# A change to a kernel

A Trainium2 kernel in raw Bass. Each change is traced through the code before it is run; then its result is given, and at the end why.

## The inputs

From the reference program:

~~~python
kernel_name = 'mk_gnn_ffn_d1_gnn_r8_331f6f'
~~~

The reference program's inputs, by name, type and shape:

~~~text
x: float32 [1250, 512]
src: int32 [21250]
dst: int32 [21250]
L0_gnn_W1: float32 [512, 2048]
L0_gnn_b1: float32 [2048]
L0_gnn_W2: float32 [2048, 512]
L0_gnn_b2: float32 [512]
L0_ffn_wg: float32 [512, 16]
L0_ffn_w0: float32 [16, 512, 1024]
L0_ffn_w1: float32 [16, 512, 1024]
L0_ffn_wo: float32 [16, 1024, 512]
~~~

## The kernel

This version passes the check below. Parts that the changes do not touch are left out, as marked.

~~~python
from contextlib import ExitStack
import concourse.bass as bass
from concourse import mybir
F32 = mybir.dt.float32
F32R = mybir.dt.float32r
F16 = mybir.dt.float16
BF16 = mybir.dt.bfloat16
I32 = mybir.dt.int32
ALU = mybir.AluOpType
ACT = mybir.ActivationFunctionType
AX_X = mybir.AxisListType.X
P = 128
# ... lines 13 to 15 left out
SLOTS = 224
SB = SLOTS - P
NO_NODE = 1300
def gnn_moe_kernel(nc, x, src, dst, W1, b1, W2, b2, wg, w0, w1, wo, out):
    N, D = x.shape
    H = W1.shape[1]
    NE = src.shape[0]
    X, _, M = w0.shape
    NT = -(-N // P)
    NP = NT * P
    LAST = N - (NT - 1) * P
    KT, HT, MT = D // P, H // P, M // P
    G = D // GROUP
    ET = -(-NE // P)
# ... lines 30 to 32 left out
    U = 4
    OH_RING = 2
    MAXG = -(-ET // U)
    FIRSTS, GROUPS = ET, MAXG + 1
    EC = ET + 2 * U
    BMAX = (2 * N + X * SLOTS) // SLOTS
# ... lines 39 to 41 left out
    ZC = 256
    NZ = NP // ZC
    HQ = 2
# ... lines 45 to 50 left out
    y_rows = nc.dram_tensor("y_rows", [BMAX * SLOTS, D], F32).ap()
    with ExitStack() as ctx:
        def sb(name, shape, dt=F32):
            return ctx.enter_context(nc.sbuf_tensor(name, shape, dt))
        def sem(name):
            return ctx.enter_context(nc.semaphore(name))
# ... lines 57 to 59 left out
        def at(name, offset, shape, dt=F32):
            return nc.alloc_sbuf_tensor_at(name, shape, dt, offset=arena_base + offset)
# ... lines 62 to 99 left out
        xt = at("xt", 51200, [P, NT, D])
# ... lines 101 to 105 left out
        LW = NT * X
        gate = at("gate", 71680, [P, 9, LW])
        btab = at("btab", 79360, [1, 32, X])
        btab2 = at("btab2", 101376, [1, 32, X])
        etab = at("etab", 81408, [P, X, X])
# ... lines 111 to 131 stand in the diff
        assert NZ * ZC == NP and MT * P == 2 * 512 and KT * 512 == (MT // 2) * D
        ident = sb("ident", [P, P])
# ... lines 134 to 151 left out
        dinv = sb("dinv", [P, NT])
# ... lines 153 to 159 left out
        c16 = sb("c16", [P, LW])
        valid = sb("valid", [P, NT])
        tok = sb("tok", [P, NT])
# ... lines 163 to 173 stand in the diff
        tops = sb("tops", [P, 8, NT])
        bidx = sb("bidx", [P, 32])
        block_expert = sb("block_expert", [1, 34], I32)
# ... lines 177 to 182 stand in the diff
        held = sb("held", [P, 3])
        idx_now = sb("idx_now", [P, 2], I32)
        ps = ctx.enter_context(nc.psum_tensor("ps", [P, 8, 512], F32))
        consts = sem("consts")
# ... lines 187 to 225 left out
        z_ps = sem("z_ps")
        z_relu = sem("z_relu")
        z_round = sem("z_round")
        z_done = sem("z_done")
        y_ps = sem("y_ps")
        y_done = sem("y_done")
        y_round = sem("y_round")
        y_split = sem("y_split")
        o_ps = sem("o_ps")
# ... lines 235 to 246 left out
        blocks_ready, tokens_known = sem("blocks_ready"), sem("tokens_known")
        place_ready, slots_ps, rows_known = sem("place_ready"), sem("slots_ps"), sem("rows_known")
        idx_ready = sem("idx_ready")
# ... lines 250 to 261 stand in the diff
        h_split = sem("h_split")
        yb_ps = sem("yb_ps")
        yb_done = sem("yb_done")
        st_ya, st_yb = sem("st_ya"), sem("st_yb")
        low_got, low_added = sem("low_got"), sem("low_added")
# ... lines 267 to 269 left out
        HM = M // 2
        def columns(w, half):
# ... lines 272 to 296 stand in the diff
                                     max_val=(NT - 1) * MAXG * GROUPS * FIRSTS + MAXG * FIRSTS + ET - 1)
            return word % FIRSTS, word // FIRSTS % GROUPS, word // (FIRSTS * GROUPS)
        def edge_column(first, i, j, n=1):
            return nc.s_assert_within(first + i * U + j, 0, EC - n,
                                      skip_runtime_bounds_check_because="the last group ends at EC or before")
        block = ctx.enter_context(nc.Block())
        @block.sync
        def _(sp):
            sp.wait_ge(edge_pad, 1)
# ... lines 306 to 324 left out
            sp.wait_ge(xs_made, NT)
            load_group(0)
            with sp.Fori(0, HG - 1) as g:
                sp.wait_ge(w1_rest, g + 1)
                sp.wait_ge(w2_rest, g + 1)
                load_group(g + 1)
            def reload(t):
                n = P if t < NT - 1 else LAST
                sp.dma_start(x_re[0:n, t % 4, :], x[t * P:t * P + n, :]).then_inc(ld_xre[t % 4], 16)
            sp.wait_ge(y_split, NT)
# ... lines 335 to 367 stand in the diff
                sp.dma_start(out[t * P:t * P + n, :], xt[0:n, t, :]).then_inc(st_out, 16)
            sp.wait_ge(st_out, 16 * NT)
        @block.gpsimd
        def _(pool):
            g = nc.gpsimd
            g.memset(erow[:, :, :], NO_NODE).then_inc(edge_pad, 1)
            g.memset(ident[:, :], 0.0).then_inc(consts, 1)
            g.memset(upper[:, :], 1.0).then_inc(consts, 1)
            pool.wait_ge(consts, 2)
            g.affine_select(out=ident[:, :], in_=ident[:, :], compare_op=ALU.not_equal, fill=1.0, base=0,
                            pattern=[[-1, P]], channel_multiplier=1).then_inc(consts, 1)
            g.affine_select(out=upper[:, :], in_=upper[:, :], compare_op=ALU.is_ge, fill=0.0, base=-1,
                            pattern=[[1, P]], channel_multiplier=-1).then_inc(consts, 1)
# ... lines 381 to 396 left out
            g.iota(bidx[:, :], pattern=[[1, 32]], base=0, channel_multiplier=0,
                   allow_small_or_imprecise_dtypes=True).then_inc(consts, 1)
            pool.wait_ge(consts, 17)
            g.affine_select(out=valid[:, :], in_=valid[:, :], compare_op=ALU.is_ge, fill=0.0, base=N - 1,
                            pattern=[[-P, NT]], channel_multiplier=-1).then_inc(consts, 1)
            pool.wait_ge(consts, CONSTS)
            def rsqrt(n, where, value, width):
                pool.wait_ge(rsqrt_in, n)
                g.tensor_tensor(where, value, minus_half[:, 0:width], ALU.pow).then_inc(rsqrt_out, 1)
            g.iota(tok[:, :], pattern=[[P, NT]], base=0, channel_multiplier=1,
# ... lines 407 to 420 stand in the diff
            g.memset(yacc[:, :, :], 0.0).then_inc(yacc_zero, 1)
            for t in range(NT):
# ... lines 423 to 426 left out
            def fetch(b):
                pool.wait_ge(g_trans, b + 1)
                g.tensor_copy(idx_now[:, 0:1], idx_all[:, 0, bass.ds(b, 1)]).then_inc(idx_ready, 1)
                g.tensor_copy(idx_now[0:SB, 1:2], idx_all[0:SB, 1, bass.ds(b, 1)]).then_inc(idx_ready, 1)
                pool.wait_ge(idx_ready, b * 2 + 2)
                hold(0)
                g.indirect_dma_start(out=grow[:, 0, :], out_offset=None, in_=xn_rows,
# ... lines 434 to 485 stand in the diff
                g.indirect_dma_start(out=ygath[0:n, t, :], out_offset=None, in_=y_rows,
                                     in_offset=bass.IndirectOffsetOnAxis(ap=sloti[0:n, 1, t:t + 1], axis=0)).then_inc(high_got[t], 16)
        @block.scalar
        def _(act):
# ... lines 490 to 552 left out
            def hidden(g, c):
                for h in range(HQ):
# ... lines 555 to 560 left out
                    s.activation(z_r[:, c % 2, h, :], z_f[:, h, :], ACT.Copy).then_inc(z_round, 1)
            act.wait_ge(ld_small, 48)
            with act.Fori(0, HG - 1) as g:
                take_b1(g)
                for c in range(NZ):
                    hidden(g, c)
# ... lines 567 to 577 stand in the diff
                    s.activation(y_r[:, t, :], yacc[:, t, :], ACT.Copy, scale=dinv[:, t:t + 1]).then_inc(y_round, 1)
            hidden(HG - 1, 0)
# ... lines 580 to 583 left out
            for t in range(NT + 4):
                if t < NT:
                    act.wait_ge(o_read, t + 1)
                    s.activation(sq[:, t % 2, :], zn[:, t % 2, :], ACT.Square).then_inc(sq_out, 1)
                if t >= 4:
# ... lines 589 to 633 stand in the diff
            steps = [0]
            def then(ins):
                steps[0] += 1
                ins.then_inc(dve, 1)
                v.wait_ge(dve, steps[0])
# ... lines 639 to 641 left out
            V.memset(zero_row[:, :], 0.0).then_inc(zero_set, 1)
# ... lines 643 to 649 stand in the diff
            v.wait_ge(edge_rows, 1)
            for q in range(2):
                V.tensor_reduce(spans[:, 0, q:q + 1], erowf[:, 2 + q, :], AX_X, ALU.min)
                then(V.tensor_reduce(spans[:, 1, q:q + 1], erowf[:, 2 + q, :], AX_X, ALU.max))
            v.wait_ge(consts, TABLE_CONSTS)
# ... lines 655 to 657 left out
            V.tensor_tensor(rel[:, 0:2, :], rel[:, 0:2, :], rel[:, 2:4, :], ALU.mult).then_inc(rel_ready, 1)
# ... lines 659 to 847 left out
            V.tensor_tensor(tops[:, 2, :], tops[:, 1, :], tops[:, 0, :], ALU.subtract).then_inc(exp_in, 1)
            then(V.tensor_tensor(gate[:, 6, :], gate[:, 4, :], gate[:, 5, :], ALU.add))
            V.tensor_tensor(routed[:, 0:LW].rearrange("p (t e) -> p t e", e=X), g3(6), over(valid[:, :]), ALU.mult).then_inc(routes, 1)
            v.wait_ge(exp_out, 1)
            then(V.tensor_scalar(tops[:, 4, :], tops[:, 3, :], 1.0, None, ALU.add))
            then(V.reciprocal(tops[:, 5, :], tops[:, 4, :]))
            then(V.tensor_tensor(tops[:, 6, :], tops[:, 5, :], tops[:, 3, :], ALU.mult))
# ... lines 855 to 874 stand in the diff
                                 part[:, 1, :, :].unsqueeze(3).broadcast_to([P, 2, NT, 32]), ALU.is_equal))
            V.tensor_tensor(blocks_of, blocks_of, tok[:, :].unsqueeze(1).unsqueeze(3).broadcast_to([P, 2, NT, 32]), ALU.mult)
            for k in range(2):
                for t in range(NT):
                    V.tensor_scalar(oh_place[:, k * NT + t, :], place[:, :], part[:, 2, k, t:t + 1], None,
                                    ALU.is_equal).then_inc(place_ready, 1)
            v.wait_ge(slots_ps, 1)
# ... lines 882 to 905 stand in the diff
            V.tensor_tensor(part[:, 1, 1, :], slotf[:, 0, :], slotf[:, 1, :], ALU.max)
            for k in range(2):
                V.tensor_tensor(part[:, 2, 0, :], tops[:, 5, :], part[:, 0, k, :], ALU.mult)
                then(V.tensor_tensor(part[:, 2, 1, :], tops[:, 6, :], part[:, 0, 1 - k, :], ALU.mult))
# ... lines 910 to 963 stand in the diff
                v.wait_ge(high_got[t], 16)
                V.scalar_tensor_tensor(xt[0:n, t, :], ygath[0:n, t, :], weight[0:n, 1, t:t + 1], xt[0:n, t, :], ALU.mult,
                                       ALU.add).then_inc(comb, 1)
        @block.tensor
        def _(pe):
            T = nc.tensor
            pe.wait_ge(consts, TABLE_CONSTS)
            pe.wait_ge(edge_rows, 1)
            for q in range(4):
                last = T.transpose(ps[:, 0, q * P:(q + 1) * P], erowf[:, q, :], ident[:, :])
# ... lines 974 to 978 left out
            for j, (c, rhs) in enumerate(((1, ident), (2, ident), (2, upper))):
                last = T.matmul(ps[0:1, 1, 16 * j:16 * j + NT], span_c[0:NT, c:c + 1], rhs[0:NT, 0:NT],
# ... lines 981 to 983 left out
            def count_edges(par, g, start):
                for j in range(U):
                    if j % 2 == 0:
                        pe.wait_ge(oh_ready, g * 2 + (j // 2 + 1))
                    for q, (lo, w) in enumerate(CCH):
                        last = T.matmul(ps[:, 3 * par + q, 0:w], oh_dst[:, bass.ds(g % OH_RING * (U * P) + j * P, P)],
# ... lines 990 to 1132 left out
            for j in range(2 * NT):
                pe.wait_ge(place_ready, j + 1)
                T.matmul(ps[:, 7, 0:32], oh_place[:, j, 0:P], oh_block[:, j, :], start=j == 0, stop=j == 2 * NT - 1)
                last = T.matmul(ps[0:SB, 1, 0:32], oh_place[:, j, P:SLOTS], oh_block[:, j, :], start=j == 0, stop=j == 2 * NT - 1)
            last.then_inc(slots_ps, 1)
            def turn_rows(b):
                pe.wait_ge(gath_a, b * 16 + 16)
                for k in range(KT):
                    T.transpose(ps[:, 0, k * P:(k + 1) * P], grow[:, 0, k * P:(k + 1) * P], ident[:, :])
                pe.wait_ge(gath_b, b * 16 + 16)
                for k in range(KT):
# ... lines 1144 to 1198 stand in the diff
    import numpy as np
    import concourse.bacc as bacc
# ... lines 1201 to 1211 left out
~~~

## The check

Each version is built for the chip and then run in the instruction-level simulator with its race detector on. The run must end, and the outputs must be finite and agree with the reference within bounds. A version can fail by a data race, a semaphore race, a deadlock, NaN or inf, wrong values, a read of memory that it has not written, or a refusal by the build. The simulator fills memory that was never written with NaN and refuses most reads of bytes that still belong to an earlier tile.

## Change 1, to the kernel above

~~~diff
--- before.py
+++ after.py
@@ -111,21 +111,21 @@
         oh_place = at("oh_place", 90112, [P, 2 * NT, SLOTS], F16)
         oh_block = at("oh_block", 99072, [P, 2 * NT, 32], F16)
         w_r = at("w_r", 0, [P, 3, 2, KT * 512], F32R)
+        w_top = at("w_top", 0, [P, 3, 2, 2 * KT * 512], BF16)
         w_l = at("w_l", 105472, [P, 3, 2, KT * 512], BF16)
-        w_b = at("w_b", 130048, [P, 2, 2, KT * 512], BF16)
-        raw = at("raw", 146432, [P, 3, KT * 512])
+        raw = [at(f"raw{i}", offset, [P, KT * 512])
+               for i, offset in enumerate((146432, 154624, 162816, 130048, 138240, 71680))]
         xT_r = at("xT_r", 171008, [P, KT, SLOTS], F32R)
+        xT_top = at("xT_top", 171008, [P, KT, 2 * SLOTS], BF16)
+        xT_l = at("xT_l", 85760, [P, KT, SLOTS], BF16)
         hT_r = at("hT_r", 174592, [P, MT, SLOTS], F32R)
+        hT_top = at("hT_top", 174592, [P, MT, 2 * SLOTS], BF16)
         hT_l = at("hT_l", 181760, [P, MT, SLOTS], F32R)
-        hT_b = at("hT_b", 188928, [P, MT, SLOTS], BF16)
-        sil = at("sil", 92160, [P, 2, SLOTS])
-        h_f = at("h_f", 93952, [P, 2, SLOTS])
+        h_f = at("h_f", 188928, [P, 2, 2, SLOTS])
+        sil = at("sil", 92160, [P, 2, 2, SLOTS])
         grow = at("grow", 95744, [P, 2, D])
         ysb = at("ysb", 99840, [P, 2, D])
-        xT_b = at("xT_b", 83968, [P, KT, SLOTS], BF16)
-        xT_l = at("xT_l", 85760, [P, KT, SLOTS], BF16)
-        low_a = at("low_a", 71680, [P, 6, D])
-        low_b = at("low_b", 87552, [P, 2, D])
+        low = at("low", 146432, [P, NT, D])
         ygath = at("ygath", 0, [P, NT, D])
         z_b = sb("z_b", [P, 2, HQ, ZC], BF16)
         z_f = sb("z_f", [P, 2, ZC])
@@ -163,11 +163,9 @@
         routed = sb("routed", [P, (NT + 1) * X], F16)
         upper_h = sb("upper_h", [P, P], F16)
         ones_h = sb("ones_h", [P, P], F16)
-        before = sb("before", [P, X, X])
         place = sb("place", [P, SLOTS], F16)
         part = sb("part", [P, 3, 2, NT])
         weight = sb("weight", [P, 2, NT])
-        low_c = sb("low_c", [P, 2, D])
         rt = sb("rt", [P, 10, X])
         slotf = sb("slotf", [P, 2, NT])
         sloti = sb("sloti", [P, 2, NT], I32)
@@ -177,6 +175,9 @@
         bef = sb("bef", [1, 34])
         block_tokens = sb("block_tokens", [1, 32], I32)
         tokens_f = sb("tokens_f", [1, 32])
+        over_f = sb("over_f", [1, 3, 32])
+        ends_f = sb("ends_f", [1, 4])
+        width_ends = sb("width_ends", [1, 4], I32)
         idx_all = sb("idx_all", [P, 2, NIDX], I32)
         credit = sb("credit", [P, 16])
         table_load = sb("table_load", [P, 1])
@@ -250,12 +251,12 @@
         gath_a, gath_b = sem("gath_a"), sem("gath_b")
         g_trans = sem("g_trans")
         xT_done = sem("xT_done")
-        ld_raw = [sem(f"ld_raw{i}") for i in range(3)]
-        first_made = sem("first_made")
-        prep_act, prep_dve, prep_pool = sem("prep_act"), sem("prep_dve"), sem("prep_pool")
+        ld_raw = [sem(f"ld_raw{i}") for i in range(6)]
+        rounded = [sem(f"rounded{i}") for i in range(6)]
+        rested = [sem(f"rested{i}") for i in range(6)]
         xT_round = sem("xT_round")
         wo_used = sem("wo_used")
-        gu_ps = sem("gu_ps")
+        g_ps, u_ps = sem("g_ps"), sem("u_ps")
         silu_done = sem("silu_done")
         h_done = sem("h_done")
         h_round = sem("h_round")
@@ -272,25 +273,12 @@
             return lambda e: w[bass.ds(e, 1), :, half * HM:(half + 1) * HM].rearrange("o (k p) m -> p (o k) m", p=P)
         def rows(w, half):
             return lambda e: w[bass.ds(e, 1), half * HM:(half + 1) * HM, :].rearrange("o (j p) d -> p (o j) d", p=P)
-        W0A, W1A, W0B, W1B = ((m, half, columns(w, half)) for half in (0, 1) for m, w in ((0, w0), (1, w1)))
-        WOA, WOB = ((2, half, rows(wo, half)) for half in (0, 1))
-        FIRST = [W0A, W1A, W0B, W1B]
-        EACH = [WOA, WOB, W0A, W1A, W0B, W1B]
-        RAW_SLOTS = 3
-        BY_POOL = (WOA, WOB, W1B)
-        BY_DVE = (W0A, W1A, W0B, W1B)
-        def low(t):
-            return low_a[:, t, :] if t < 6 else low_b[:, t - 6, :] if t < 8 else low_c[:, t - 8, :]
-        def count(pieces, kinds):
-            return sum(p in kinds for p in pieces)
-        FREE = [
-            lambda b: lambda e: e.wait_ge(wo_used, b + 1),
-            lambda b: lambda e: e.wait_ge(yb_ps, b + 1),
-            lambda b: lambda e: e.wait_ge(gu_ps, b * MT + MT // 2),
-            lambda b: lambda e: e.wait_ge(gu_ps, b * MT + MT // 2),
-            lambda b: lambda e: e.wait_ge(gu_ps, b * MT + MT),
-            lambda b: lambda e: e.wait_ge(gu_ps, b * MT + MT),
-        ]
+        W0A, W1A, W0B, W1B, WOA, WOB = range(6)
+        PLACE = ((0, 0), (1, 0), (0, 1), (1, 1), (2, 0), (2, 1))
+        SOURCE = (columns(w0, 0), columns(w1, 0), columns(w0, 1), columns(w1, 1), rows(wo, 0), rows(wo, 1))
+        PAIRS = MT // 2
+        WIDTHS = ((SLOTS, 2), (192, 2), (160, 2), (160, 1))
+        OVER = (192, 160, P)
         TABLE_CONSTS, ONE_HOT_CONSTS, CONSTS = 8, 12, 18
         def read_run(engine, t):
             word = engine.value_load(run_table[0:1, bass.ds(t, 1)], min_val=2 * FIRSTS,
@@ -335,33 +323,33 @@
             for t in range(4):
                 reload(t)
             sp.wait_ge(y_ps, HG * NT + 1)
-            for i in range(RAW_SLOTS):
-                sp.dma_start(raw[:, i, :].rearrange("p (k m) -> p k m", m=512), FIRST[i][2](0)).then_inc(ld_raw[i], 16)
+            def load(piece, e):
+                sp.dma_start(raw[piece][:, :].rearrange("p (k m) -> p k m", m=512), SOURCE[piece](e)).then_inc(ld_raw[piece], 16)
+            for piece in (W0A, W1A, W0B):
+                load(piece, 0)
             for t in range(NT):
                 sp.wait_ge(xn_done, t + 1)
                 n = P if t < NT - 1 else LAST
                 sp.dma_start(xn_rows[t * P:t * P + n, :], xn2[0:n, t % 2, :]).then_inc(st_xn[t % 2], 16)
                 if t + 4 < NT:
                     reload(t + 4)
-            for i in range(RAW_SLOTS, len(FIRST)):
-                sp.wait_ge(prep_act, i - RAW_SLOTS + 1)
-                sp.wait_ge(prep_dve, i - RAW_SLOTS + 1)
-                sp.dma_start(raw[:, i % RAW_SLOTS, :].rearrange("p (k m) -> p k m", m=512),
-                             FIRST[i][2](0)).then_inc(ld_raw[i % RAW_SLOTS], 16)
+            sp.wait_ge(o_ps, NT)
+            load(W1B, 0)
             sp.wait_ge(blocks_ready, 1)
-            n_blocks = sp.value_load(block_expert[0:1, 33:34], min_val=X, max_val=BMAX)
-            with sp.Fori(0, n_blocks) as b:
+            last_block = sp.value_load(block_expert[0:1, 32:33], min_val=X - 1, max_val=BMAX - 1)
+            sp.wait_ge(rows_known, 1)
+            def load_down(b):
                 own = sp.value_load(block_expert[0:1, bass.ds(b, 1)], min_val=0, max_val=X - 1)
+                for piece in (WOA, WOB):
+                    sp.wait_ge(rested[piece], b + 1)
+                    load(piece, own)
+            with sp.Fori(0, last_block) as b:
+                load_down(b)
                 nxt = sp.value_load(block_expert[0:1, bass.ds(b + 1, 1)], min_val=0, max_val=X - 1)
-                for i, piece in enumerate(EACH):
-                    slot = (len(FIRST) + i) % RAW_SLOTS
-                    before = (FIRST + EACH)[:len(FIRST) + i - RAW_SLOTS + 1]
-                    if before[-1] in BY_DVE:
-                        sp.wait_ge(prep_dve, b * count(EACH, BY_DVE) + count(before, BY_DVE))
-                    if before[-1] in BY_POOL:
-                        sp.wait_ge(prep_pool, b * count(EACH, BY_POOL) + count(before, BY_POOL) + 1)
-                    sp.dma_start(raw[:, slot, :].rearrange("p (k m) -> p k m", m=512),
-                                 piece[2](own if i < 2 else nxt)).then_inc(ld_raw[slot], 16)
+                for piece in (W0A, W1A, W0B, W1B):
+                    sp.wait_ge(rested[piece], b + 1)
+                    load(piece, nxt)
+            load_down(last_block)
             for t in range(NT):
                 sp.wait_ge(comb, t + 1)
                 n = P if t < NT - 1 else LAST
@@ -407,14 +395,11 @@
                    allow_small_or_imprecise_dtypes=True).then_inc(consts, 1)
             g.iota(place[:, :], pattern=[[1, SLOTS]], base=0, channel_multiplier=0,
                    allow_small_or_imprecise_dtypes=True).then_inc(consts, 1)
-            g.memset(before[:, :, :], 1.0).then_inc(consts, 1)
             g.memset(routed[:, :], 0.0).then_inc(consts, 1)
             g.tensor_copy(upper_h[:, :], upper[:, :]).then_inc(consts, 1)
             g.tensor_copy(ones_h[:, :], ones[:, :]).then_inc(consts, 1)
-            pool.wait_ge(consts, CONSTS + 6)
+            pool.wait_ge(consts, CONSTS + 5)
             g.tensor_tensor(tok[:, :], tok[:, :], valid[:, :], ALU.mult).then_inc(consts, 1)
-            g.affine_select(out=before[:, :, :], in_=before[:, :, :], compare_op=ALU.is_ge, fill=0.0, base=-1,
-                            pattern=[[1, X], [-1, X]], channel_multiplier=0).then_inc(consts, 1)
             rsqrt(1, small[:, 0, :], small[:, 1, :], NT)
             rsqrt(2, dinv[:, :], small[:, 2, :], NT)
             pool.wait_ge(agg_ps, KT * len(NCH))
@@ -434,52 +419,27 @@
                                      in_offset=bass.IndirectOffsetOnAxis(ap=idx_now[:, 0:1], axis=0)).then_inc(gath_a, 16)
                 g.indirect_dma_start(out=grow[0:SB, 1, :], out_offset=None, in_=xn_rows,
                                      in_offset=bass.IndirectOffsetOnAxis(ap=idx_now[0:SB, 1:2], axis=0)).then_inc(gath_b, 16)
-            def first_rest(piece, i):
-                m, half, _ = piece
-                pool.wait_ge(first_made, i + 1)
-                if piece not in BY_POOL:
-                    g.tensor_tensor(w_l[:, m, half, :], raw[:, i % RAW_SLOTS, :], w_r[:, m, half, :].bitcast(F32),
-                                    ALU.subtract).then_inc(prep_dve, 1)
-                else:
-                    for lo, done in ((0, prep_dve), (KT * 256, prep_pool)):
-                        g.tensor_tensor(w_l[:, m, half, lo:lo + KT * 256], raw[:, i % RAW_SLOTS, lo:lo + KT * 256],
-                                        w_r[:, m, half, lo:lo + KT * 256].bitcast(F32), ALU.subtract).then_inc(done, 1)
-            def rest(piece, stream, b):
-                m, half, _ = piece
-                pool.wait_ge(prep_act, b * len(EACH) + stream + 1)
-                g.tensor_tensor(w_l[:, m, half, :], raw[:, stream % RAW_SLOTS, :],
-                                w_r[:, m, half, :].bitcast(F32), ALU.subtract).then_inc(prep_pool, 1)
-            for i, piece in enumerate(FIRST[:2]):
-                first_rest(piece, i)
             pool.wait_ge(slots_ready, 1)
             pool.wait_ge(st_xn[0], 16 * (NT // 2))
             pool.wait_ge(st_xn[1], 16 * (NT // 2))
             fetch(0)
-            for i, piece in enumerate(FIRST[2:]):
-                first_rest(piece, i + 2)
             pool.wait_ge(blocks_ready, 1)
             last_block = pool.value_load(block_expert[0:1, 32:33], min_val=X - 1, max_val=BMAX - 1)
-            with pool.Fori(0, last_block) as b:
+            with pool.Fori(0, last_block + 1) as b:
                 fetch(b + 1)
-                for i, piece in enumerate(EACH):
-                    if piece in BY_POOL:
-                        rest(piece, len(FIRST) + i, b)
-            fetch(last_block + 1)
-            rest(WOA, len(FIRST), last_block)
-            rest(WOB, len(FIRST) + 1, last_block)
             pool.wait_ge(rows_known, 1)
+            for piece in (W0A, W1A, W0B):
+                pool.wait_ge(rested[piece], last_block + 1)
             pool.wait_ge(st_ya, last_block * 16 + 16)
             pool.wait_ge(st_yb, last_block * 16 + 16)
             hold(1)
             for t in range(NT):
                 n = P if t < NT - 1 else LAST
-                g.indirect_dma_start(out=low(t)[0:n, :], out_offset=None, in_=y_rows,
+                g.indirect_dma_start(out=low[0:n, t, :], out_offset=None, in_=y_rows,
                                      in_offset=bass.IndirectOffsetOnAxis(ap=sloti[0:n, 0, t:t + 1], axis=0)).then_inc(low_got, 16)
-            rest(W1B, len(FIRST) + 5, last_block)
-            pool.wait_ge(gu_ps, last_block * MT + MT)
+            pool.wait_ge(u_ps, last_block * PAIRS + PAIRS)
             pool.wait_ge(st_ya, last_block * 16 + 32)
             pool.wait_ge(st_yb, last_block * 16 + 32)
-            pool.wait_ge(prep_act, last_block * len(EACH) + len(FIRST + EACH))
             hold(2)
             for t in range(NT):
                 n = P if t < NT - 1 else LAST
@@ -567,11 +527,10 @@
                 round_w1(g + 1)
                 round_w2(g + 1)
             take_b1(HG - 1)
-            def make_first(i):
-                m, half, _ = FIRST[i]
-                act.wait_ge(ld_raw[i % RAW_SLOTS], (i // RAW_SLOTS + 1) * 16)
-                s.activation(w_r[:, m, half, :], raw[:, i % RAW_SLOTS, :], ACT.Copy).then_inc(prep_act, 1)
-                s.activation(w_b[:, m, half, :], raw[:, i % RAW_SLOTS, :], ACT.Copy).then_inc(first_made, 1)
+            def round_weights(piece, n):
+                act.wait_ge(ld_raw[piece], n * 16)
+                m, half = PLACE[piece]
+                s.activation(w_r[:, m, half, :], raw[piece][:, :], ACT.Copy).then_inc(rounded[piece], 1)
             def round_y(c):
                 for t in (2 * c, 2 * c + 1):
                     act.wait_ge(y_done, (HG - 1) * NT + t + 2)
@@ -589,45 +548,57 @@
                     act.wait_ge(xnT_ps, t - 3)
                     s.activation(xnT[:, t % 2, :], ps[:, 2 + t % 2, :], ACT.Copy).then_inc(xnT_done, 1)
             act.wait_ge(o_ps, NT)
-            make_first(0)
+            round_weights(W0A, 1)
             act.wait_ge(exp_in, 1)
             s.activation(tops[:, 3, :], tops[:, 2, :], ACT.Exp).then_inc(exp_out, 1)
-            for i in range(1, len(FIRST)):
-                make_first(i)
+            for piece in (W1A, W0B, W1B):
+                round_weights(piece, 1)
             act.wait_ge(blocks_ready, 1)
-            n_blocks = act.value_load(block_expert[0:1, 33:34], min_val=X, max_val=BMAX)
-            def round_piece(piece, stream, b, free, part=None):
-                m, half, _ = piece
-                slot = stream % RAW_SLOTS
-                if part in (None, 0):
-                    act.wait_ge(ld_raw[slot], (b * (len(EACH) // RAW_SLOTS) + stream // RAW_SLOTS + 1) * 16)
-                    free(act)
-                lo, hi = (0, KT * 512) if part is None else (part * KT * 256, (part + 1) * KT * 256)
-                ins = s.activation(w_r[:, m, half, lo:hi], raw[:, slot, lo:hi], ACT.Copy)
-                if part in (None, 1):
-                    ins.then_inc(prep_act, 1)
+            last_block = act.value_load(block_expert[0:1, 32:33], min_val=X - 1, max_val=BMAX - 1)
             def take_xT(b):
                 act.wait_ge(g_trans, b + 2)
                 s.activation(xT_r[:, :, 0:P], ps[:, 0, :].rearrange("p (k n) -> p k n", k=KT), ACT.Copy)
                 s.activation(xT_r[:, :, P:SLOTS], ps[:, 1, 0:KT * SB].rearrange("p (k n) -> p k n", k=KT), ACT.Copy).then_inc(xT_round, 1)
-            take_xT(0)
-            s.activation(table_load[:, 0:1], dinv[:, 0:1], ACT.Silu)
-            with act.Fori(0, n_blocks) as b:
-                for m in range(MT):
-                    act.wait_ge(gu_ps, b * MT + m + 1)
-                    s.activation(sil[:, m % 2, :], ps[:, 2 + m % 2, 0:SLOTS], ACT.Silu).then_inc(silu_done, 1)
-                    round_piece(EACH[m // 2], len(FIRST) + m // 2, b, FREE[m // 2](b), m % 2)
-                    act.wait_ge(h_done, b * MT + m + 3)
-                    s.activation(hT_r[:, m, :], h_f[:, m % 2, :], ACT.Copy).then_inc(h_round, 1)
-                take_xT(b + 1)
-                for i in (4, 5):
-                    round_piece(EACH[i], len(FIRST) + i, b, FREE[i](b))
+            def gate(b, p):
+                act.wait_ge(g_ps, b * PAIRS + p + 1)
+                s.activation(sil[:, p % 2, :, :], ps[:, 2 + p % 2, 0:2 * SLOTS].rearrange("p (j n) -> p j n", j=2),
+                             ACT.Silu).then_inc(silu_done, 1)
+            def round_hidden(b, p):
+                act.wait_ge(h_done, b * PAIRS + p + 3)
+                s.activation(hT_r[:, 2 * p:2 * p + 2, :], h_f[:, p % 2, :, :], ACT.Copy).then_inc(h_round, 1)
+            def store_rows(b):
                 act.wait_ge(yb_ps, b + 2)
                 act.wait_ge(st_ya, b * 16 + 16)
                 s.activation(ysb[:, 0, :], ps[:, 6, :], ACT.Copy).then_inc(yb_done, 1)
                 act.wait_ge(yb_done, b * 2 + 4)
                 act.dma_start(y_rows[bass.ds(b * SLOTS, P), :], ysb[:, 0, :]).then_inc(st_ya, 16)
                 act.dma_start(y_rows[bass.ds(b * SLOTS + P, SB), :], ysb[0:SB, 1, :]).then_inc(st_yb, 16)
+            def expert(b, last):
+                gate(b, 0)
+                act.wait_ge(wo_used, b + 1)
+                round_weights(WOA, b + 1)
+                round_hidden(b, 0)
+                gate(b, 1)
+                act.wait_ge(yb_ps, b + 1)
+                round_weights(WOB, b + 1)
+                round_hidden(b, 1)
+                for p, piece in ((2, W0A), (3, W1A)):
+                    gate(b, p)
+                    if not last:
+                        act.wait_ge(u_ps, b * PAIRS + PAIRS // 2)
+                        round_weights(piece, b + 2)
+                    round_hidden(b, p)
+                if not last:
+                    take_xT(b + 1)
+                    act.wait_ge(u_ps, b * PAIRS + PAIRS)
+                    for piece in (W0B, W1B):
+                        round_weights(piece, b + 2)
+                store_rows(b)
+            take_xT(0)
+            s.activation(table_load[:, 0:1], dinv[:, 0:1], ACT.Silu)
+            with act.Fori(0, last_block) as b:
+                expert(b, False)
+            expert(last_block, True)
         @block.vector
         def _(v):
             V = nc.vector
@@ -643,7 +614,7 @@
             V.memset(st6[:, :, :], 0.0).then_inc(h_done, 2)
             V.memset(run_table[0:1, :], 0).then_inc(oh_free, OH_RING * U // 2)
             for j, (free, n) in enumerate(((c_row, 2), (ct_done, 1), (g_trans, 1), (yb_done, 2), (st_ya, 16), (st_yb, 16),
-                                            (y_done, 1), (wo_used, 1), (yb_ps, 1), (prep_pool, 1), (z_ps, 1), (z_done, 2), (y_ps, 1))):
+                                            (y_done, 1), (wo_used, 1), (yb_ps, 1), (rested[WOA], 1), (rested[WOB], 1), (z_ps, 1), (z_done, 2), (y_ps, 1))):
                 V.memset(credit[:, j:j + 1], 0.0).then_inc(free, n)
             v.wait_ge(ld_edge, 16 * (6 if EREST else 4))
             V.tensor_copy(erowf[:, :, :], erow[:, :, :]).then_inc(edge_rows, 1)
@@ -855,20 +826,25 @@
             chosen = gate[:, 4:6, :]
             v.wait_ge(rank_ps, 1)
             then(V.tensor_copy(rt[:, 0, :], ps[:, 6, LW:LW + X]))
-            def rounded(out, value, tmp):
+            def to_whole(out, value, tmp):
                 then(V.tensor_scalar(tmp, value, ROUND, None, ALU.add))
                 then(V.tensor_scalar(out, tmp, -ROUND, None, ALU.add))
             then(V.tensor_scalar(rt[:, 1, :], rt[:, 0, :], 1.0 / SLOTS, 0.5 - 0.5 / SLOTS, ALU.mult, ALU.add))
-            rounded(rt[:, 2, :], rt[:, 1, :], rt[:, 3, :])
+            to_whole(rt[:, 2, :], rt[:, 1, :], rt[:, 3, :])
             then(V.tensor_scalar(rt[:, 2, :], rt[:, 2, :], 1.0, None, ALU.max))
-            then(V.tensor_tensor(etab[:, :, :], before[:, :, :], rt[:, 2, :].unsqueeze(1).broadcast_to([P, X, X]), ALU.mult))
+            by_expert = lambda a: rt[:, a, :].unsqueeze(1).broadcast_to([P, X, X])
+            then(V.scalar_tensor_tensor(rt[:, 7, :], rt[:, 0, :], float(X), c16[:, 0:X], ALU.mult, ALU.add))
+            then(V.tensor_scalar(rt[:, 8, :], c16[:, 0:X], float(X), 65536.0, ALU.is_ge, ALU.mult))
+            then(V.tensor_tensor(rt[:, 7, :], rt[:, 7, :], rt[:, 8, :], ALU.add))
+            then(V.tensor_tensor(etab[:, :, :], by_expert(7), rt[:, 7, :].unsqueeze(2).broadcast_to([P, X, X]), ALU.is_gt))
+            then(V.tensor_tensor(etab[:, :, :], etab[:, :, :], by_expert(2), ALU.mult))
             then(V.tensor_reduce(rt[:, 4, :], etab[:, :, :], AX_X, ALU.add))
             then(V.scalar_tensor_tensor(g3(0), rt[:, 4, :].unsqueeze(1).broadcast_to([P, NT, X]), float(SLOTS),
                                         ps[:, 6, 0:LW].rearrange("p (t e) -> p t e", e=X), ALU.mult, ALU.add))
             then(V.tensor_tensor(gate[:, 7:9, :], chosen, gate[:, 0, :].unsqueeze(1).broadcast_to([P, 2, LW]), ALU.mult))
             then(V.tensor_reduce(slotf[:, :, :], gate[:, 7:9, :].rearrange("p k (t e) -> p k t e", e=X), AX_X, ALU.add))
             then(V.tensor_scalar(part[:, 0, :, :], slotf[:, :, :], 1.0 / SLOTS, 0.5 / SLOTS - 0.5, ALU.mult, ALU.add))
-            rounded(part[:, 1, :, :], part[:, 0, :, :], part[:, 2, :, :])
+            to_whole(part[:, 1, :, :], part[:, 0, :, :], part[:, 2, :, :])
             then(V.scalar_tensor_tensor(part[:, 2, :, :], part[:, 1, :, :], -float(SLOTS), slotf[:, :, :], ALU.mult, ALU.add))
             blocks_of = oh_block[:, :, :].rearrange("p (k t) b -> p k t b", k=2)
             then(V.tensor_tensor(blocks_of, bidx[:, :].unsqueeze(1).unsqueeze(1).broadcast_to([P, 2, NT, 32]),
@@ -882,24 +858,45 @@
             V.tensor_copy(idx_all[:, 0, :], ps[:, 7, 0:NIDX])
             V.tensor_copy(idx_all[0:SB, 1, :], ps[0:SB, 1, 0:NIDX]).then_inc(slots_ready, 1)
             then(V.tensor_tensor(rt[:, 5, :], rt[:, 4, :], rt[:, 2, :], ALU.add))
-            ends = rt[:, 5, :]
-            bt = btab[:, :, :]
-            then(V.tensor_tensor(bt, bidx[0:1, :].unsqueeze(2).broadcast_to([1, 32, X]),
-                                 ends[0:1, :].unsqueeze(1).broadcast_to([1, 32, X]), ALU.is_ge))
+            bt, bt2 = btab[:, :, :], btab2[:, :, :]
+            blocks = bidx[0:1, :].unsqueeze(2).broadcast_to([1, 32, X])
+            experts = lambda row: row.unsqueeze(1).broadcast_to([1, 32, X])
+            V.tensor_tensor(bt, blocks, experts(rt[0:1, 5, :]), ALU.is_ge)
+            then(V.tensor_tensor(bt2, blocks, experts(rt[0:1, 4, :]), ALU.is_ge))
+            then(V.tensor_tensor(bt2, bt2, bt, ALU.subtract))
+            then(V.tensor_tensor(bt, bt2, experts(c16[0:1, 0:X]), ALU.mult))
             then(V.tensor_reduce(bef[0:1, 0:32], bt, AX_X, ALU.add))
+            then(V.tensor_scalar(bef[0:1, 0:32], bef[0:1, 0:32], -1.0, float(X), ALU.mult, ALU.add))
             then(V.tensor_scalar(bef[0:1, 0:32], bef[0:1, 0:32], float(X - 1), None, ALU.min))
-            then(V.tensor_scalar(bef[0:1, 32:33], ends[0:1, X - 1:X], -1.0, None, ALU.add))
-            then(V.tensor_copy(bef[0:1, 33:34], ends[0:1, X - 1:X]))
+            then(V.tensor_reduce(bef[0:1, 33:34], rt[0:1, 5, :], AX_X, ALU.max))
+            then(V.tensor_scalar(bef[0:1, 32:33], bef[0:1, 33:34], -1.0, None, ALU.add))
             V.tensor_copy(block_expert[0:1, :], bef[0:1, :]).then_inc(blocks_ready, 1)
-            then(V.tensor_tensor(btab2[:, :, :], bidx[0:1, :].unsqueeze(2).broadcast_to([1, 32, X]),
-                                 rt[0:1, 4, :].unsqueeze(1).broadcast_to([1, 32, X]), ALU.is_ge))
-            then(V.tensor_tensor(btab2[:, :, :], btab2[:, :, :], bt, ALU.subtract))
             then(V.scalar_tensor_tensor(rt[0:1, 6, :], rt[0:1, 4, :], float(SLOTS), rt[0:1, 0, :], ALU.mult, ALU.add))
-            then(V.tensor_tensor(btab2[:, :, :], btab2[:, :, :], rt[0:1, 6, :].unsqueeze(1).broadcast_to([1, 32, X]), ALU.mult))
-            then(V.tensor_reduce(tokens_f[0:1, :], btab2[:, :, :], AX_X, ALU.add))
+            then(V.tensor_tensor(bt2, bt2, experts(rt[0:1, 6, :]), ALU.mult))
+            then(V.tensor_reduce(tokens_f[0:1, :], bt2, AX_X, ALU.add))
             then(V.scalar_tensor_tensor(tokens_f[0:1, :], bidx[0:1, :], -float(SLOTS), tokens_f[0:1, :], ALU.mult, ALU.add))
-            then(V.tensor_scalar(tokens_f[0:1, :], tokens_f[0:1, :], 0.0, float(SLOTS), ALU.max, ALU.min))
-            V.tensor_copy(block_tokens[0:1, :], tokens_f[0:1, :]).then_inc(tokens_known, 1)
+            for i, most_tokens in enumerate(OVER):
+                then(V.tensor_scalar(over_f[0:1, i, :], tokens_f[0:1, :], float(most_tokens), None, ALU.is_gt))
+                then(V.scalar_tensor_tensor(over_f[0:1, i, :], bidx[0:1, :], 1.0, over_f[0:1, i, :], ALU.add, ALU.mult))
+            then(V.tensor_reduce(ends_f[0:1, 0:3], over_f[0:1, :, :], AX_X, ALU.max))
+            then(V.tensor_copy(ends_f[0:1, 3:4], bef[0:1, 33:34]))
+            V.tensor_copy(width_ends[0:1, :], ends_f[0:1, :]).then_inc(tokens_known, 1)
+            def rest_weights(piece, n):
+                m, half = PLACE[piece]
+                v.wait_ge(rounded[piece], n)
+                V.tensor_tensor(w_l[:, m, half, :], raw[piece][:, :], w_r[:, m, half, :].bitcast(F32),
+                                ALU.subtract).then_inc(rested[piece], 1)
+            def take_xT(b):
+                v.wait_ge(xT_round, b + 1)
+                V.tensor_tensor(xT_l[:, :, 0:P], ps[:, 0, :].rearrange("p (k n) -> p k n", k=KT),
+                                xT_r[:, :, 0:P].bitcast(F32), ALU.subtract)
+                V.tensor_tensor(xT_l[:, :, P:SLOTS], ps[:, 1, 0:KT * SB].rearrange("p (k n) -> p k n", k=KT),
+                                xT_r[:, :, P:SLOTS].bitcast(F32), ALU.subtract).then_inc(xT_done, 1)
+            for piece in (W0A, W1A):
+                rest_weights(piece, 1)
+            take_xT(0)
+            for piece in (W0B, W1B):
+                rest_weights(piece, 1)
             then(V.tensor_tensor(part[:, 0, 0, :], slotf[:, 0, :], slotf[:, 1, :], ALU.is_lt))
             then(V.tensor_scalar(part[:, 0, 1, :], part[:, 0, 0, :], -1.0, 1.0, ALU.mult, ALU.add))
             V.tensor_tensor(part[:, 1, 0, :], slotf[:, 0, :], slotf[:, 1, :], ALU.min)
@@ -910,54 +907,43 @@
                 then(V.tensor_tensor(weight[:, k, :], part[:, 2, 0, :], part[:, 2, 1, :], ALU.add))
             V.tensor_copy(sloti[:, :, :], part[:, 1, :, :]).then_inc(rows_known, 1)
             v.wait_ge(blocks_ready, 1)
-            n_blocks = v.value_load(block_expert[0:1, 33:34], min_val=X, max_val=BMAX)
-            def rest_piece(piece, stream, b, free, part=None):
-                m, half, _ = piece
-                lo, hi = (0, KT * 512) if part is None else (part * KT * 256, (part + 1) * KT * 256)
-                if part in (None, 0):
-                    v.wait_ge(ld_raw[stream % RAW_SLOTS], (b * (len(EACH) // RAW_SLOTS) + stream // RAW_SLOTS + 1) * 16)
-                    free(v)
-                ins = V.tensor_copy(w_b[:, m, half, lo:hi], raw[:, stream % RAW_SLOTS, lo:hi])
-                if piece not in BY_POOL:
-                    if part in (None, 1):
-                        v.wait_ge(prep_act, b * len(EACH) + stream + 1)
-                    if part is None:
-                        ins = V.tensor_tensor(w_l[:, m, half, :], raw[:, stream % RAW_SLOTS, :],
-                                              w_r[:, m, half, :].bitcast(F32), ALU.subtract)
-                    if part == 1:
-                        ins = V.tensor_tensor(w_l[:, m, half, :], raw[:, stream % RAW_SLOTS, :],
-                                              w_r[:, m, half, :].bitcast(F32), ALU.subtract)
-                if part in (None, 1):
-                    ins.then_inc(prep_dve, 1)
-            def take_xT(b):
-                v.wait_ge(xT_round, b + 1)
-                V.tensor_copy(xT_b[:, :, :], xT_r[:, :, :].bitcast(F32))
-                V.tensor_tensor(xT_l[:, :, 0:P], ps[:, 0, :].rearrange("p (k n) -> p k n", k=KT),
-                                xT_r[:, :, 0:P].bitcast(F32), ALU.subtract)
-                V.tensor_tensor(xT_l[:, :, P:SLOTS], ps[:, 1, 0:KT * SB].rearrange("p (k n) -> p k n", k=KT),
-                                xT_r[:, :, P:SLOTS].bitcast(F32), ALU.subtract).then_inc(xT_done, 1)
-            take_xT(0)
-            with v.Fori(0, n_blocks) as b:
-                for m in range(MT):
-                    v.wait_ge(silu_done, b * MT + m + 1)
-                    V.tensor_tensor(h_f[:, m % 2, :], ps[:, 4 + m % 2, 0:SLOTS], sil[:, m % 2, :], ALU.mult).then_inc(h_done, 1)
-                    if m >= 4:
-                        rest_piece(EACH[m // 2], len(FIRST) + m // 2, b, FREE[m // 2](b), m % 2)
-                    v.wait_ge(h_done, b * MT + m + 3)
-                    V.tensor_copy(hT_b[:, m, :], h_f[:, m % 2, :])
-                    v.wait_ge(h_round, b * MT + m + 1)
-                    V.tensor_tensor(hT_l[:, m, :], h_f[:, m % 2, :], hT_r[:, m, :].bitcast(F32), ALU.subtract).then_inc(h_split, 1)
-                take_xT(b + 1)
-                for i in (4, 5):
-                    rest_piece(EACH[i], len(FIRST) + i, b, FREE[i](b))
+            last_block = v.value_load(block_expert[0:1, 32:33], min_val=X - 1, max_val=BMAX - 1)
+            def gated(b, p):
+                v.wait_ge(u_ps, b * PAIRS + p + 1)
+                v.wait_ge(silu_done, b * PAIRS + p + 1)
+                V.tensor_tensor(h_f[:, p % 2, :, :], ps[:, 4 + p % 2, 0:2 * SLOTS].rearrange("p (j n) -> p j n", j=2),
+                                sil[:, p % 2, :, :], ALU.mult).then_inc(h_done, 1)
+            def rest_hidden(b, p):
+                v.wait_ge(h_done, b * PAIRS + p + 3)
+                v.wait_ge(h_round, b * PAIRS + p + 1)
+                V.tensor_tensor(hT_l[:, 2 * p:2 * p + 2, :], h_f[:, p % 2, :, :], hT_r[:, 2 * p:2 * p + 2, :].bitcast(F32),
+                                ALU.subtract).then_inc(h_split, 1)
+            def add_low():
+                for t in range(NT):
+                    n = P if t < NT - 1 else LAST
+                    v.wait_ge(low_got, 16 * NT)
+                    V.scalar_tensor_tensor(xt[0:n, t, :], low[0:n, t, :], weight[0:n, 0, t:t + 1], xt[0:n, t, :], ALU.mult,
+                                           ALU.add).then_inc(low_added, 1)
+            def expert(b, last):
+                for p, piece in enumerate((WOA, WOB, W0A, W1A)):
+                    gated(b, p)
+                    if piece in (WOA, WOB):
+                        rest_weights(piece, b + 1)
+                    elif not last:
+                        rest_weights(piece, b + 2)
+                    rest_hidden(b, p)
+                if last:
+                    add_low()
+                else:
+                    take_xT(b + 1)
+                    for piece in (W0B, W1B):
+                        rest_weights(piece, b + 2)
                 v.wait_ge(yb_ps, b + 2)
                 v.wait_ge(st_yb, b * 16 + 16)
                 V.tensor_copy(ysb[0:SB, 1, :], ps[0:SB, 7, :]).then_inc(yb_done, 1)
-            for t in range(NT):
-                n = P if t < NT - 1 else LAST
-                v.wait_ge(low_got, 16 * NT)
-                V.scalar_tensor_tensor(xt[0:n, t, :], low(t)[0:n, :], weight[0:n, 0, t:t + 1], xt[0:n, t, :], ALU.mult,
-                                       ALU.add).then_inc(low_added, 1)
+            with v.Fori(0, last_block) as b:
+                expert(b, False)
+            expert(last_block, True)
             for t in range(NT):
                 n = P if t < NT - 1 else LAST
                 v.wait_ge(low_added, t + 1)
@@ -1144,55 +1130,49 @@
                     last = T.transpose(ps[:, 1, k * SB:(k + 1) * SB], grow[0:SB, 1, k * P:(k + 1) * P], ident[0:SB, 0:SB])
                 last.then_inc(g_trans, 1)
             pe.wait_ge(blocks_ready, 1)
-            n_blocks = pe.value_load(block_expert[0:1, 33:34], min_val=X, max_val=BMAX)
             turn_rows(0)
-            def expert(b, width):
-                parts = [(6, 0, P), (7, P, width - P)][:1 + (width > P)]
+            def expert(b, width, n_parts):
                 pe.wait_ge(xT_done, b + 1)
-                for m in range(MT):
-                    half, col = divmod(m * P, HM)
-                    if col == 0:
-                        done = FIRST[:2 * half + 2]
-                        pe.wait_ge(prep_act, b * len(EACH) + len(done))
-                        pe.wait_ge(prep_dve, b * count(EACH, BY_DVE) + len(done))
-                        pe.wait_ge(prep_pool, b * count(EACH, BY_POOL) + count(done, BY_POOL) + 1)
-                    pe.wait_ge(h_done, b * MT + m + 1)
-                    for mat, bank in ((0, 2), (1, 4)):
-                        for k in range(KT):
-                            cols = slice(k * HM + col, k * HM + col + P)
-                            for w, a in ((w_r, xT_r), (w_b, xT_l), (w_l, xT_b)):
-                                last = T.matmul(ps[:, bank + m % 2, 0:width], w[:, mat, half, cols], a[:, k, 0:width],
-                                                start=k == 0 and w is w_r, stop=k == KT - 1 and w is w_l)
-                    last.then_inc(gu_ps, 1)
+                for p in range(PAIRS):
+                    half = p // (PAIRS // 2)
+                    if p % (PAIRS // 2) == 0:
+                        for piece in ((W0A, W1A), (W0B, W1B))[half]:
+                            pe.wait_ge(rested[piece], b + 1)
+                    pe.wait_ge(h_done, b * PAIRS + p + 1)
+                    for mat, bank, done in ((0, 2, g_ps), (1, 4, u_ps)):
+                        for j in range(2):
+                            col = (2 * p + j) * P % HM
+                            for k in range(KT):
+                                lo = k * HM + col
+                                into = ps[:, bank + p % 2, j * SLOTS:j * SLOTS + width]
+                                T.matmul(into, w_r[:, mat, half, lo:lo + P], xT_r[:, k, 0:width], start=k == 0, stop=False)
+                                T.matmul(into, w_top[:, mat, half, 2 * lo + 1:2 * (lo + P):2], xT_l[:, k, 0:width],
+                                         start=False, stop=False)
+                                last = T.matmul(into, w_l[:, mat, half, lo:lo + P], xT_top[:, k, 1:2 * width:2],
+                                                start=False, stop=k == KT - 1)
+                        last.then_inc(done, 1)
                 turn_rows(b + 1)
                 pe.wait_ge(yb_done, b * 2 + 2)
                 for m in range(MT):
                     half, j = divmod(m, MT // 2)
                     if j == 0:
-                        done = FIRST + EACH[:half + 1]
-                        pe.wait_ge(prep_act, b * len(EACH) + len(done))
-                        pe.wait_ge(prep_pool, b * count(EACH, BY_POOL) + count(done, BY_POOL) + 1)
-                    pe.wait_ge(h_split, b * MT + m + 1)
-                    for bank, lo, n in parts:
-                        for h, w in ((hT_r, w_r), (hT_l, w_r), (hT_b, w_l)):
-                            last = T.matmul(ps[0:n, bank, :], h[:, m, lo:lo + n], w[:, 2, half, j * D:(j + 1) * D],
-                                            start=m == 0 and h is hT_r, stop=m == MT - 1 and h is hT_b)
+                        pe.wait_ge(rested[(WOA, WOB)[half]], b + 2)
+                    if m % 2 == 0:
+                        pe.wait_ge(h_split, b * PAIRS + m // 2 + 1)
+                    cols = slice(j * D, (j + 1) * D)
+                    for bank, lo, n in ((6, 0, P), (7, P, SB))[:n_parts]:
+                        T.matmul(ps[0:n, bank, :], hT_r[:, m, lo:lo + n], w_r[:, 2, half, cols], start=m == 0, stop=False)
+                        T.matmul(ps[0:n, bank, :], hT_l[:, m, lo:lo + n], w_r[:, 2, half, cols], start=False, stop=False)
+                        last = T.matmul(ps[0:n, bank, :], hT_top[:, m, 2 * lo + 1:2 * (lo + n):2], w_l[:, 2, half, cols],
+                                        start=False, stop=m == MT - 1)
                     if m == MT // 2 - 1:
                         last.then_inc(wo_used, 1)
                 last.then_inc(yb_ps, 1)
             pe.wait_ge(tokens_known, 1)
-            with pe.Fori(0, n_blocks) as b:
-                tokens = pe.value_load(block_tokens[0:1, bass.ds(b, 1)], min_val=0, max_val=SLOTS)
-                with pe.If(tokens > 160):
-                    with pe.If(tokens > 192):
-                        expert(b, SLOTS)
-                    with pe.Else():
-                        expert(b, 192)
-                with pe.Else():
-                    with pe.If(tokens > P):
-                        expert(b, 160)
-                    with pe.Else():
-                        expert(b, P)
+            ends = [pe.value_load(width_ends[0:1, i:i + 1], min_val=0, max_val=BMAX) for i in range(4)]
+            for i, (width, n_parts) in enumerate(WIDTHS):
+                with pe.Fori(ends[i - 1] if i else 0, ends[i]) as b:
+                    expert(b, width, n_parts)
 INPUTS = ["x", "src", "dst", "L0_gnn_W1", "L0_gnn_b1", "L0_gnn_W2", "L0_gnn_b2",
           "L0_ffn_wg", "L0_ffn_w0", "L0_ffn_w1", "L0_ffn_wo"]
 def kernel(**inputs):
~~~

### Trace

1. Inventory, in diff order.
- Arena: `w_b`, `xT_b`, `hT_b`, `low_a`, `low_b` go. `w_top`, `xT_top`, `hT_top` alias the F32R tensors, `raw` becomes six buffers, `h_f` and `sil` hold pairs, `low` lies over raw.
- Small tensors: `before`, `low_c` go; `over_f`, `ends_f`, `width_ends` come.
- Semaphores: `rounded[6]`, `rested[6]`, six `ld_raw`, `g_ps`/`u_ps`.
- SP: per-piece loads. Pool: `before` and the rests go, new waits precede the gathers.
- ACT: paired gate, peeled last block. DVE: credits, sorted expert order, `width_ends`, all rests, `add_low`.
- PE: paired banks, strided bf16 operands, four width loops.

2. Sizes. The assertion `MT * P == 2 * 512` gives MT=8, and `KT * 512 == (MT // 2) * D` is met by D=512, KT=4. `btab` [1,32,X] runs from 79360 to the etab offset 81408, which fits X=16. NT is 10 if N is just below `NO_NODE`.

3. Arena bytes. A raw piece is 8192 B. The offsets 146432, 154624, 162816 end at 171008; 130048 and 138240 end at 146432; 71680 ends at 79872. `w_l` ends at 130048. `xT_r` ends at 174592, `hT_r` at 181760, `hT_l` at 188928, `h_f` (3584 B) at 192512. `sil` 92160+3584=95744 meets `grow`. `xT_l` ends at 87552. The only overlaps are in time.

4. Does raw[5] (WOB) land on live `gate` or `btab`? It covers 71680..79872. SP waits `rows_known` before `load_down`, and the vector engine raises that after the last use of gate, btab and slotf. This closes. raw[4] follows the same wait.

5. raw[3] (W1B) at 130048 is loaded after `sp.wait_ge(o_ps, NT)`, with `xn_done` NT behind it. Formerly ACT wrote these bytes as `w_b` after the same `o_ps` wait, but also after its own earlier work. The former tenant is in left-out lines, so this remains a residual risk.

6. `low` is 10·2048=20480 B, 146432..166912, over raw[0..2]. Pool waits `rested` of W0A, W1A, W0B at last_block+1. Each has one initial rest plus one for each b below last_block, so exactly that many, and no reload follows. `ygath` 0..20480 covers w_r matrix 0 and part of W1A; `u_ps` last·4+4 means PE has finished both. Both gathers are ordered.

7. Does the low gather read only stored rows? `st_ya` ≥ last·16+16 is a credit of 16 plus blocks 0..last-1. The low slot is the minimum over two different experts, and the last block belongs to the last expert in order, so the minimum lies earlier. Holds.

8. Expert order. Key = count·16 + c16. The code reads `X - sum` as the expert, so c16 must be 16-e; its fill is left out, but `is_ge X` then marks expert 0 alone, which matches the preloads `load(piece, 0)`. Keys stay distinct: count·16+16 against (count+1)·16+1. All are below 2^24. etab[i,j] = key_j > key_i, times blocks_j, summed over j: the start block. The block total is the maximum of row 5. Table and starts agree.

9. Width ends. Tokens = start·224+count-224b; thresholds 192, 160, 128 give nested sets, so the three ends are monotone and at most the total. Every block with more than 160 tokens lies before ends[1]. Widths never fall short. Equal ends give a `Fori` an empty range; the Trainium skill does not say how the builder treats one.

10. Accumulation. In bank 2+p%2, group j=0 finishes all k before j=1 starts. Its `start=True` clears bits of the whole bank, not data, by the Trainium skill's PSUM page. Nothing adds to j=0 afterwards. Safe.

11. Stale columns. Silu reads 448 columns although width may be 128. They hold earlier bank contents: wide blocks come first, and otherwise the banks had earlier users. The resulting hT columns produce only y rows above the token count, which no slot names. With n_parts=1 bank 7 is copied stale into unused rows.

12. Bf16 views. `2*lo+1 : 2*(lo+P) : 2` picks 128 upper halves, maximum index 4095 of 4096. `1:2*width:2` gives width elements. Starts are 2-byte aligned, legal for bf16. Truncation touches only the small correction terms. Operand pairs are both bf16 or both F32R, and n matches.

13. Pair semaphores. `h_done` has credit 2; PE for pair p waits 4b+p+1, so pair p-2 is multiplied and its banks are free. ACT gate p follows `round_hidden(p-1)`, which waits 4b+p+2, so sil[p%2] was read. `h_f[p%2]` is rewritten after `h_round` of p-1. `h_split` waits 4b+m//2+1. All counts match one increment per pair.

14. Weights. W0A: first `rested`=1; PE waits b+1; SP waits b+1 then loads the next; ACT waits ld_raw 16(b+2) and `u_ps` 4b+2; DVE raises b+2. WOA: credit 1, SP waits b+1, ACT waits wo_used b+1 and 16(b+1), PE waits b+2. WOB is the same with `yb_ps`. W0B/W1B use 4b+4. w_l is written after `rounded`, hence after the same PE wait. No early overwrite.

15. Cycle hunt, b=0. DVE gated 0 needs PE pair 0; ACT then rounds WOA, loaded after rows_known, which precedes the DVE loop. Gated 2 needs pair 2, whose `h_done` 3 came from gated 0. PE turns rows 1, ACT and DVE take xT, PE needs yb_done 2 (credit) and all h_split. Middle b=7: PE needs yb_done 16 = 2+14. Last: `add_low` needs only stores through last-1; PE's `turn_rows(last+1)` has pool's `fetch(last+1)`, waiting g_trans last+2 = credit + last+1 turns. It ends.

16. xT: PE waits xT_done b+1 before turn_rows(b+1) rewrites banks 0 and 1; DVE subtracts after `xT_round`, so ACT and DVE never share a bank there. `xT_r` is rewritten after turn_rows, thus after the up matmuls.

17. Removed `before` instructions lower the `consts` total from CONSTS+8 to CONSTS+6, and the pool wait goes to CONSTS+5, matching five increments. Would another engine still wait for +7 or +8? Such a wait could only be in left-out lines; no printed one exceeds it.

18. Names. The function `rounded` becomes `to_whole`, both calls changed; ACT's local `gate` shadows the tensor only there. Credits are 14 of 16 columns. Space shrinks.

19. Weighing. No fault is found in the printed lines. The riskiest new access is the `low` gather over raw[0..2], closed by `pool.wait_ge(rested[piece], last_block + 1)`. Residual risks are the unseen `consts` waits and the earlier tenant at 130048. The forecast is a pass.

Verdict before the run: it passes the check (chance of passing: 77 in 100).

### Result

The version read memory that it had not written, or went out of bounds.

~~~text
RuntimeError: Attempt to read data for sbuf tensor w_top_99 (id: 57) accessed memory that's potentially conflicting with
  - w_r_98 (line 61, 
~~~

## Trying a fix

The message refuses a read of `w_top_99`, id 57, because its bytes conflict with `w_r_98`; the number 61 belongs to `w_r_98`, and the text is cut after it. `w_top` and `w_r` are separate tensors at offset 0. ACT writes only `w_r` in `round_weights`; PE then reads those bytes through `w_top`, which nothing ever writes. They still belong to `w_r`, so semaphore order cannot help. The added `w_top = at(...)` line set it off. `xT_top` over `xT_r` at 171008 and `hT_top` over `hT_r` at 174592 have the same slip. The repair can give each bf16 operand the identity of the written tensor. A `bitcast` view at the three declarations does so, keeps every stepped slice, and needs no restored bf16 copies.

~~~diff
--- before.py
+++ after.py
@@ -112,13 +112,13 @@
         oh_block = at("oh_block", 99072, [P, 2 * NT, 32], F16)
         w_r = at("w_r", 0, [P, 3, 2, KT * 512], F32R)
-        w_top = at("w_top", 0, [P, 3, 2, 2 * KT * 512], BF16)
+        w_top = w_r[:, :, :, :].bitcast(BF16)
         w_l = at("w_l", 105472, [P, 3, 2, KT * 512], BF16)
         raw = [at(f"raw{i}", offset, [P, KT * 512])
                for i, offset in enumerate((146432, 154624, 162816, 130048, 138240, 71680))]
         xT_r = at("xT_r", 171008, [P, KT, SLOTS], F32R)
-        xT_top = at("xT_top", 171008, [P, KT, 2 * SLOTS], BF16)
+        xT_top = xT_r[:, :, :].bitcast(BF16)
         xT_l = at("xT_l", 85760, [P, KT, SLOTS], BF16)
         hT_r = at("hT_r", 174592, [P, MT, SLOTS], F32R)
-        hT_top = at("hT_top", 174592, [P, MT, 2 * SLOTS], BF16)
+        hT_top = hT_r[:, :, :].bitcast(BF16)
         hT_l = at("hT_l", 181760, [P, MT, SLOTS], F32R)
         h_f = at("h_f", 188928, [P, 2, 2, SLOTS])
~~~

The three reads now name the tensors that ACT wrote, and the waits on `rested`, `xT_done` and `h_split` already follow those writes. Offsets and space stay the same. The new risk is `bitcast` to a narrower type: it must double the last dimension and accept stepped slices, while the printed uses keep four bytes. A hidden second fault is possible, such as a left-out `consts` wait above the new total. A pass is more likely than not. Chance of passing: 72 in 100.

The patched version passed the check.

The run confirms that views of the written tensors satisfy the whole check; it was not run on a chip. Reads keep the same bytes and waits, so the patch quiets the refusal while the program does the same as before. It adds no order and gives up no overlap and no part of the change. The `xT_top` and `hT_top` lines follow from the same pattern; no run tested them alone.

## Why change 1 failed

The rule that decides the case comes from the check's text and the message: bytes belong to the tensor through which they were written, and another tensor placed at the same offset does not inherit them. Before the change, the bf16 operands `w_b`, `xT_b` and `hT_b` were separate tensors with their own writes, by ACT or by `V.tensor_copy`, so each read found its own name as owner.

By the code, only the checker objects. `pe.wait_ge(rested[piece], b + 1)` follows `v.wait_ge(rounded[piece], n)`, so the rounding has finished. The odd bf16 elements are the upper halves of the stored words, at element-aligned addresses. The chip was not run.

The trace in hindsight. Step 12 went wrong. It checked indices, alignment and operand dtypes of `2*lo+1 : 2*(lo+P) : 2`, but never asked who writes `w_top` under that name. Step 1 had already recorded that `w_top`, `xT_top` and `hT_top` "alias the F32R tensors". Step 3 then said "The only overlaps are in time". That is false for these three pairs: each pair is live together by design, one name written and the other read.

The surrounding code shows the form for a second dtype on one tensor, `w_r[:, m, half, :].bitcast(F32)`. Comparing it with the separate allocation would have exposed the slip before the run.

The `low` gather, which step 19 called the riskiest access, is a written reuse of dead space. It also stands in the patched version, which passed, as do the `consts` counts and the W1B load at 130048. Step 19's "No fault is found in the printed lines" is false as well: the `w_top` declaration and its read by PE are both printed. Apart from the cause, step 11 says that the width may be 128, but the least width in `WIDTHS` is 160. Step 2's ground for NT is also loose: an N from 1281 to 1299 would give 11, and it is the 20480 bytes between `xt` at 51200 and `gate` at 71680 that fit NT=10.

To carry over. When a change adds a second tensor at the offset of a live one to reinterpret its dtype, look for a write under the new name. If there is none, this checker refuses most reads through that name, the matmuls' here among them, whereas a bitcast of the written tensor passed.
